# A change to a kernel

A Trainium2 kernel in raw Bass. Each change is traced through the code before it is run; then its result is given, and at the end why.

## The inputs

From the reference program:

~~~python
kernel_name = 'mk_flamingo_gated_d1_seqx_r4_d77ec5'
~~~

The reference program's inputs, by name, type and shape:

~~~text
x: float32 [4, 512, 512]
itok_BxS_13_99985: int32 [4, 512]
ctx_2048: float32 [4, 512, 512]
g_xattn: float32 [1]
g_ffn: float32 [1]
L0_ffn_w_gate: float32 [2048, 512]
L0_ffn_w_up: float32 [2048, 512]
L0_ffn_w_down: float32 [512, 2048]
~~~

## The kernel

This version passes the check below. Parts that the changes do not touch are left out, as marked.

~~~python
from contextlib import ExitStack
import concourse.bass as bass
from concourse import mybir
F32 = mybir.dt.float32
F32R = mybir.dt.float32r
BF16 = mybir.dt.bfloat16
I32 = mybir.dt.int32
ALU = mybir.AluOpType
ACT = mybir.ActivationFunctionType
AX_X = mybir.AxisListType.X
P = 128
T = 2048
D = 512
F = 2048
E = 4
NT = T // P
DC = D // P
FC = F // P
NQ = F // 512
VOCAB = 25000
PER_EXPERT = VOCAB // E
NI = NT + E - 1
N_LEAD = NT - 3
LN_EPS = 1e-5
Q_EPS = 1e-5
QB = 128.0
MAGIC = 12582912.0
HAD_SCALE = float(F) ** -0.5
C_ID, C_H, C_TRI, C_ONE, C_IOTA = 0, P, 2 * P, 3 * P, 4 * P
C_TOK, C_ROW = 5 * P, 5 * P + NT
C_PART, C_N = 5 * P + 2 * NT, 5 * P + 2 * NT + 4
def ds(i, n=1):
    return bass.ds(i, n)
class Steps:
    def __init__(self, eng, sem, base=0):
        self.eng, self.sem, self.base, self.n = eng, sem, base, 0
    def did(self, ins):
        ins.then_inc(self.sem, 1)
        self.n += 1
        return self.n
    def wait(self, number=None):
        self.eng.wait_ge(self.sem, self.base + (self.n if number is None else number))
def gated_moe_bitnet_kernel(nc, x, ids, ctxt, wgate, wup, wdown, gates, consts, out):
    with ExitStack() as persistent:
        def sb(name, shape, dt, stack=persistent):
            return stack.enter_context(nc.sbuf_tensor(name, shape, dt))
        def sem(name):
            return persistent.enter_context(nc.semaphore(name))
        cst = sb("cst", [P, C_N], F32)
        ident = cst[:, C_ID:C_ID + P]
        had = cst[:, C_H:C_H + P]
        ident_bf = sb("ident_bf", [P, P], BF16)
        xs = sb("xs", [P, NT, D], F32)
        wq = sb("wq", [P, 3, DC * F], BF16)
# ... lines 55 to 75 left out
        relu_top = sb("relu_top", [P, 1], F32)
        minus_127 = sb("minus_127", [P, P], BF16)
        down_sum = sb("down_sum", [P, D], BF16)
# ... lines 79 to 83 left out
        up_s = sb("up_s", [P, NT], F32)
# ... lines 85 to 133 left out
        mixed = sb("mixed", [P, 2, FC, P], F32, late)
        mT = sb("mT", [P, 2, 4, P], F32, late)
        y = sb("y", [P, 2, F], F32, late)
        yq = sb("yq", [P, 2, F], BF16, late)
        yqT = sb("yqT", [P, 2, 4, P], BF16, late)
# ... lines 139 to 141 left out
        yrec = sb("yrec", [P, 2], F32, late)
        yqs = sb("yqs", [P, 2], F32, late)
        out_s = sb("out_s", [P, NT], F32, late)
        res = sb("res", [P, 2, D], F32, late)
        late.close()
        bank = [persistent.enter_context(nc.psum_tensor(f"bank{b}", [P, 512], F32)) for b in range(8)]
        ps_xT, ps_h, ps_aT, ps_y, ps_rank, ps_order, ps_wsum = (bank[b] for b in (0, 1, 2, 3, 4, 5, 6))
        ps_gate, ps_up, ps_mT, ps_had, ps_yT, ps_down, ps_xqT = bank[0], (bank[1], bank[2]), *bank[3:8]
        yT_bf = ps_yT[:, :].bitcast(BF16).rearrange("p (b m) -> p b m", m=P)
        xqT_bf = ps_xqT[:, 0:D // 2].bitcast(BF16).rearrange("p (b m) -> p b m", m=P)
        in_small = sem("in_small")
        in_slot = [sem(f"in_slot{c}") for c in range(4)]
        gathered = [sem(f"gathered{t}") for t in range(4)]
# ... lines 155 to 165 left out
        wclip_set, wq_set = sem("wclip_set"), sem("wq_set")
# ... lines 167 to 169 left out
        down_sum_done, down_sum_set, top_set = sem("down_sum_done"), sem("down_sum_set"), sem("top_set")
        xqT_done, xqT_set = sem("xqT_done"), sem("xqT_set")
        gate_done, up_done, sg_set, prod_set = sem("gate_done"), sem("up_done"), sem("sg_set"), sem("prod_set")
        mixed_set, mT_done, mT_set = sem("mixed_set"), sem("mT_done"), sem("mT_set")
        had_done, y_set = sem("had_done"), sem("y_set")
        yqs_set, yround_set, yq_set = sem("yqs_set"), sem("yround_set"), sem("yq_set")
        yT_done, yqT_set, down_done, res_set = sem("yT_done"), sem("yqT_set"), sem("down_done"), sem("res_set")
        stored = [sem("stored0"), sem("stored1")]
        res_free = sem("res_free")
        block = persistent.enter_context(nc.Block())
        W_DRAM = (wgate, wup, wdown)
        @block.sync
        def _(sp):
            sp.dma_start(idt[:, :], ids).then_inc(in_small, 16)
            sp.dma_start(cst[:, :], consts).then_inc(in_small, 16)
            sp.dma_start(gate_in[:, :], gates).then_inc(in_small, 16)
            for e in range(E):
                sp.dma_start(stage[:, e, :], ctxt[:, e, :]).then_inc(in_slot[e], 16)
            for w in range(3):
                for c in range(4):
                    if w == 0:
                        sp.wait_ge(ct_lo_set, c + 1)
                    else:
                        sp.wait_ge(wq_set, 4 * (w - 1) + c + 1)
                    sp.dma_start(stage[:, c, :], W_DRAM[w][:, c, :]).then_inc(in_slot[c], 16)
# ... lines 195 to 201 left out
            def gather(t):
                pool.indirect_dma_start(out=xs[:, t, :], out_offset=None, in_=x,
                                        in_offset=bass.IndirectOffsetOnAxis(ap=order[:, t:t + 1], axis=0),
                                        bounds_check=T - 1).then_inc(gathered[min(t, 3)], 16)
            def item_scale(k, n):
                b = k % 2
                pool.wait_ge(stats_set, k + 1)
                nc.gpsimd.tensor_scalar(item_var[:, b:b + 1], item_mv[:, b, 1:2], 1.0, LN_EPS, ALU.mult,
                                        ALU.add).then_inc(pool_step, 1)
                pool.wait_ge(pool_step, n + 1)
                nc.gpsimd.tensor_tensor(item_rstd[:, b:b + 1], item_var[:, b:b + 1], neg_half[:, :],
                                        ALU.pow).then_inc(rstd_set, 1)
                return n + 1
# ... lines 215 to 223 left out
            def ffn_scale(t, n):
                b = t % 2
                pool.wait_ge(fstats_set, t + 1)
                nc.gpsimd.tensor_scalar(ffn_var[:, b:b + 1], ffn_mv[:, b, 1:2], 1.0, LN_EPS, ALU.mult,
                                        ALU.add).then_inc(pool_step, 1)
                pool.wait_ge(pool_step, n + 1)
                nc.gpsimd.tensor_tensor(ffn_rstd[:, b:b + 1], ffn_var[:, b:b + 1], neg_half[:, :],
                                        ALU.pow).then_inc(pool_step, 1)
                pool.wait_ge(pool_step, n + 2)
                nc.gpsimd.tensor_scalar(ffn_shift[:, b:b + 1], ffn_mv[:, b, 0:1], ffn_rstd[:, b:b + 1], -1.0,
                                        ALU.mult, ALU.mult).then_inc(frstd_set, 1)
                return n + 2
            def ffn_factors(t):
                b = t % 2
                pool.wait_ge(xamax_set, t + 1)
                if t >= 2:
                    pool.wait_ge(sg_set, NQ * (t - 1))
                nc.gpsimd.tensor_scalar(gate_s[:, b:b + 1], xamax[:, b:b + 1], gate_c[:, :], 1.0, ALU.mult, ALU.mult)
                nc.gpsimd.tensor_scalar(up_s[:, t:t + 1], xamax[:, b:b + 1], up_c[:, :], 1.0, ALU.mult,
                                        ALU.mult).then_inc(factors_set, 1)
# ... lines 244 to 263 left out
        def _(pe):
            def f32_transposes(bank_, src, done):
                for c in range(4):
                    last = nc.tensor.transpose(bank_[:, c * P:(c + 1) * P], src(c), ident)
                last.then_inc(done, 1)
# ... lines 269 to 280 left out
            def expert_of(k):
                return pe.value_load(exp_tab[0:1, ds(k)], min_val=0, max_val=E - 1)
            def product(bank_, lhs_hi, lhs_lo, e, done):
                last = None
                for c in range(DC):
                    cols = slice(c * P, (c + 1) * P)
                    for n, (l, r) in enumerate(((lhs_hi, ct_hi), (lhs_hi, ct_lo), (lhs_lo, ct_hi))):
                        last = nc.tensor.matmul(bank_[:, :], l[:, cols], r[:, ds(e * DC + c), :],
                                                start=(c == 0 and n == 0), stop=(c == DC - 1 and n == 2))
                last.then_inc(done, 1)
            def x_transposes(k, b):
                pe.wait_ge(xn_set, k + 1)
                f32_transposes(ps_xT, lambda c: xn[:, b, c * P:(c + 1) * P], xT_done)
            def up_product(k, b, first=False):
                e = expert_of(k)
                pe.wait_ge(xT_hi_set, k + 1)
                pe.wait_ge(xT_lo_set, k + 1)
                if not first:
                    pe.wait_ge(act_set, k)
                product(ps_h, xT_hi[:, :], xT_lo[:, :], e, h_done)
            def a_transposes(k):
                pe.wait_ge(act_set, k + 1)
                f32_transposes(ps_aT, lambda c: act[:, c * P:(c + 1) * P], aT_done)
            def down_product(k):
                e = expert_of(k)
                pe.wait_ge(aT_hi_set, k + 1)
                pe.wait_ge(aT_lo_set, k + 1)
                product(ps_y, aT_hi[:, :], aT_lo[:, :], e, y_done)
# ... lines 309 to 315 left out
            with pe.Fori(0, 3) as w:
                for i in range(6):
                    k = w * 6 + (i + 1)
                    up_product(k, (i + 1) % 2)
                    if i == 2:
                        pe.wait_ge(wabs_set, w * 4 + 4)
                        nc.tensor.matmul(ps_wsum[:, 0:4], cst[:, C_ONE:C_ONE + P],
                                         wabs[:, :], start=True, stop=True).then_inc(wsum_done, 1)
                    x_transposes(k + 1, i % 2)
                    down_product(k - 1)
                    a_transposes(k)
            down_product(NI - 1)
            def x_int_transposes(t, b):
                pe.wait_ge(xq_set, t + 1)
                for c in range(DC):
                    last = nc.tensor.transpose(xqT_bf[:, c, :], xq[:, b, c * P:(c + 1) * P], ident_bf[:, :])
                last.then_inc(xqT_done, 1)
            def body(t, b, gu=True, had_=True, down=True, down_last=True, xt=True):
                for n in range(NQ):
                    y_quarter = down if n >= 2 else down_last
                    m = (n - 2) % NQ
                    q_down = (t - 3) * NQ + (n - 2)
                    if had_:
                        if n % 2 == 0:
                            pe.wait_ge(mixed_set, (t - 2) * 2 + (n // 2 + 1))
                        f32_transposes(ps_mT, lambda c: mixed[:, b, 4 * n + c, :], mT_done)
                    if y_quarter:
                        pe.wait_ge(yq_set, q_down + 1)
                        for g in range(4):
                            block_ = m * 4 + g
                            last = nc.tensor.transpose(yT_bf[:, g, :],
                                                       yq[:, 1 - b if n >= 2 else b, block_ * P:(block_ + 1) * P],
                                                       ident_bf[:, :])
                        last.then_inc(yT_done, 1)
                    if gu:
                        if n == 0:
                            pe.wait_ge(xqT_set, t + 1)
                        q = t * NQ + n
                        if not (isinstance(q, int) and q == 0):
                            pe.wait_ge(sg_set, q)
                        for c in range(DC):
                            last = nc.tensor.matmul(ps_gate[:, :], xqT[:, b, c, :],
                                                    wq[:, 0, c * F + 512 * n:c * F + 512 * (n + 1)],
                                                    start=(c == 0), stop=(c == DC - 1))
                        last.then_inc(gate_done, 1)
                        if not (isinstance(q, int) and q < 2):
                            pe.wait_ge(prod_set, q - 1)
                        for c in range(DC):
                            last = nc.tensor.matmul(ps_up[n % 2][:, :], xqT[:, b, c, :],
                                                    wq[:, 1, c * F + 512 * n:c * F + 512 * (n + 1)],
                                                    start=(c == 0), stop=(c == DC - 1))
                        last.then_inc(up_done, 1)
                    if xt and n == 3:
                        x_int_transposes(t + 1, 1 - b)
                    if had_:
                        q = (t - 2) * NQ + n
                        pe.wait_ge(mT_set, q + 1)
                        if not (isinstance(q, int) and q == 0):
                            pe.wait_ge(y_set, q)
                        for c in range(4):
                            last = nc.tensor.matmul(ps_had[:, c * P:(c + 1) * P], mT[:, n % 2, c, :], had,
                                                    start=True, stop=True)
                        last.then_inc(had_done, 1)
                    if y_quarter:
                        pe.wait_ge(yqT_set, q_down + 1)
                        if m == 0:
                            if not (isinstance(t, int) and t == 3):
                                pe.wait_ge(res_set, t - 3)
                            nc.tensor.matmul(ps_down[:, :], minus_127[:, :], down_sum[:, :], start=True, stop=False)
                        for g in range(4):
                            block_ = m * 4 + g
                            last = nc.tensor.matmul(ps_down[:, :], yqT[:, m % 2, g, :],
                                                    wq[:, 2, block_ * D:(block_ + 1) * D],
                                                    start=False, stop=(m == 3 and g == 3))
                        last.then_inc(down_done, 1)
            pe.wait_ge(id_bf_set, 1)
            x_int_transposes(0, 0)
            pe.wait_ge(wq_set, 12)
            for t in range(4):
                body(t, t % 2, had_=t >= 2, down=t >= 3, down_last=False)
                if t == 0:
                    for g in range(FC):
                        last = nc.tensor.matmul(ps_down[:, :], ident_bf[:, :], wq[:, 2, g * D:(g + 1) * D],
                                                start=(g == 0), stop=(g == FC - 1))
                    last.then_inc(down_sum_done, 1)
                    pe.wait_ge(down_sum_set, 1)
                    pe.wait_ge(top_set, 1)
            with pe.Fori(2, NT // 2 - 1) as pair:
                for b in range(2):
                    t = pair * 2
                    body(t + b, b)
            for t in range(NT - 2, NT + 4):
                body(t, t % 2, gu=t < NT, had_=t < NT + 2, down=t < NT + 3, xt=t < NT - 1)
        @block.scalar
        def _(act_e):
            act_e.wait_ge(in_small, 48)
            nc.scalar.activation(tanh_g[:, :], gate_in[:, :], ACT.Tanh).then_inc(tanh_done, 1)
            nc.scalar.activation(item_var[:, :], gate_in[:, :], ACT.Silu).then_inc(act_step, 1)
            for e in range(E):
                act_e.wait_ge(in_slot[e], 16)
                nc.scalar.activation(ct_hi[:, e * DC:(e + 1) * DC, :].rearrange("p c n -> p (c n)"), stage[:, e, :],
                                     ACT.Copy).then_inc(ct_hi_set, 1)
            def x_upper(k, b):
                act_e.wait_ge(xT_done, k + 1)
                nc.scalar.activation(xT_hi[:, :], ps_xT[:, :], ACT.Copy).then_inc(xT_hi_set, 1)
            def silu_h(k, first=False):
                act_e.wait_ge(h_done, k + 1)
                nc.scalar.activation(sil, ps_h[:, :], ACT.Silu).then_inc(sil_set, 1)
            def a_upper(k):
                act_e.wait_ge(aT_done, k + 1)
                nc.scalar.activation(aT_hi[:, :], ps_aT[:, :], ACT.Copy).then_inc(aT_hi_set, 1)
            def weight_abs(w, c):
                act_e.wait_ge(in_slot[c], w * 16 + 32)
                nc.scalar.activation(wq[:, 2, c * F:(c + 1) * F], stage[:, c, :], ACT.Abs,
                                     accum_out=wabs[:, c:c + 1]).then_inc(wabs_set, 1)
            def weight_round(w, c):
                act_e.wait_ge(wclip_set, w * 4 + (c + 1))
                act_e.wait_ge(ct_hi_set, E)
                nc.scalar.activation(wq[:, ds(w), c * F:(c + 1) * F].rearrange("p a n -> p (a n)"), stage[:, c, :], ACT.Copy,
                                     bias=-MAGIC).then_inc(wq_set, 1)
# ... lines 436 to 452 left out
            def x_int_evacuate(t, b):
                act_e.wait_ge(xqT_done, t + 1)
                nc.scalar.activation(xqT[:, b, :, :], xqT_bf[:, :, :], ACT.Copy).then_inc(xqT_set, 1)
            def to_integers(quarter, b):
                nc.scalar.activation(quarter, quarter, ACT.Copy, bias=MAGIC,
                                     scale=yqs[:, b:b + 1]).then_inc(yround_set, 1)
            def body(t, b, gu=True, had_=True, rnd=True, rnd_last=True, down=True, down_last=True, xt=True):
                for n in range(NQ):
                    if had_:
                        q = (t - 2) * NQ + n
                        act_e.wait_ge(mT_done, q + 1)
                        if not (isinstance(q, int) and q < 2):
                            act_e.wait_ge(had_done, q - 1)
                        nc.scalar.activation(mT[:, n % 2, :, :].rearrange("p c m -> p (c m)"), ps_mT[:, :],
                                             ACT.Copy).then_inc(mT_set, 1)
                    if down if n >= 2 else down_last:
                        q = (t - 3) * NQ + (n - 2)
                        act_e.wait_ge(yT_done, q + 1)
                        if not (isinstance(q, int) and q < 2):
                            act_e.wait_ge(down_done, q - 1)
                        nc.scalar.activation(yqT[:, n % 2, :, :], yT_bf[:, :4, :], ACT.Copy).then_inc(yqT_set, 1)
                    rounding = rnd if n >= 1 else rnd_last
                    m, o = (n - 1) % NQ, 1 - b if n >= 1 else b
                    quarter = y[:, o, 512 * m:512 * (m + 1)]
                    if rounding and n != 1:
                        to_integers(quarter, o)
                    if gu:
                        q = t * NQ + n
                        act_e.wait_ge(gate_done, q + 1)
                        if not (isinstance(q, int) and q < 2):
                            act_e.wait_ge(prod_set, q - 1)
                        if n == 0:
                            act_e.wait_ge(factors_set, t + 1)
                        nc.scalar.activation(sg[:, n % 2, :], ps_gate[:, :], ACT.Silu,
                                             scale=gate_s[:, b:b + 1]).then_inc(sg_set, 1)
                    if rounding and n == 1:
                        act_e.wait_ge(yqs_set, t - 3 + 1)
                        to_integers(quarter, o)
                    if rounding:
                        act_e.wait_ge(yround_set, (t - 3) * NQ + (n - 1) + 1)
                        nc.scalar.activation(yq[:, o, 512 * m:512 * (m + 1)], quarter, ACT.Relu, scale=-1.0,
                                             bias=relu_top[:, :]).then_inc(yq_set, 1)
                    if xt and n == 0:
                        ln_normalise(t + 1, 1 - b)
                    if xt and n == 2:
                        ln_round(t + 1, 1 - b)
                    if xt and n == 3:
                        x_int_evacuate(t + 1, 1 - b)
                    if had_:
                        q = (t - 2) * NQ + n
                        act_e.wait_ge(had_done, q + 1)
                        nc.scalar.activation(y[:, b, 512 * n:512 * (n + 1)], ps_had[:, :], ACT.Copy).then_inc(y_set, 1)
            def ln_normalise(t, b):
                act_e.wait_ge(frstd_set, t + 1)
                act_e.wait_ge(ct_hi_set, E)
                nc.scalar.activation(xn2[:, b, :], xs[:, ds(t), :].rearrange("p a n -> p (a n)"), ACT.Identity,
                                     scale=ffn_rstd[:, b:b + 1], bias=ffn_shift[:, b:b + 1]).then_inc(xn2_set, 1)
            def ln_round(t, b):
                act_e.wait_ge(xqs_set, t + 1)
                nc.scalar.activation(xn2[:, b, :], xn2[:, b, :], ACT.Copy, bias=MAGIC,
                                     scale=xqs[:, b:b + 1]).then_inc(xround_set, 1)
            ln_normalise(0, 0)
            ln_round(0, 0)
            x_int_evacuate(0, 0)
            act_e.wait_ge(top_set, 1)
            for t in range(4):
                body(t, t % 2, had_=t >= 2, rnd=t >= 3, rnd_last=False, down=t >= 3, down_last=False)
                if t == 0:
                    act_e.wait_ge(down_sum_done, 1)
                    nc.scalar.activation(down_sum[:, :], ps_down[:, :], ACT.Copy).then_inc(down_sum_set, 1)
            with act_e.Fori(2, NT // 2 - 1) as pair:
                for b in range(2):
                    t = pair * 2
                    body(t + b, b)
            for t in range(NT - 2, NT + 4):
                body(t, t % 2, gu=t < NT, had_=t < NT + 2, rnd=t < NT + 3, down=t < NT + 3, xt=t < NT - 1)
        @block.vector
        def _(dve):
            tt, ts, stt = nc.vector.tensor_tensor, nc.vector.tensor_scalar, nc.vector.scalar_tensor_tensor
            st = Steps(dve, dve_step)
            dve.wait_ge(in_small, 48)
            for e in range(1, E):
                st.did(ts(member[:, e, :], idt[:, :], float(PER_EXPERT * e), None, ALU.is_ge))
            nc.vector.tensor_copy(ident_bf[:, :], ident).then_inc(id_bf_set, 1)
            st.did(nc.vector.memset(incl[:, :], 1.0))
            st.wait()
# ... lines 539 to 542 left out
            def ct_lower(e):
                dve.wait_ge(ct_hi_set, e + 1)
                hi = ct_hi[:, e * DC:(e + 1) * DC, :].rearrange("p c n -> p (c n)")
                lo = ct_lo[:, e * DC:(e + 1) * DC, :].rearrange("p c n -> p (c n)")
                tt(lo, stage[:, e, :], hi.bitcast(F32), ALU.subtract).then_inc(ct_lo_set, 1)
# ... lines 548 to 617 left out
            L, X = N_LEAD, N_LEAD + E - 1
# ... lines 619 to 630 left out
            def tile_of(k):
                return dve.value_load(tile_tab[0:1, ds(k)], min_val=0, max_val=NT - 1)
            def rows(tau):
                return xs[:, ds(tau), :].rearrange("p a n -> p (a n)")
            def stats(k, b, s):
                tau = tile_of(k)
                s.did(nc.vector.bn_stats(item_stats[:, b, :], rows(tau)))
                s.wait()
                nc.vector.memset(spacer[:, :], 0.0)
                nc.vector.bn_aggr(item_mv[:, b, :], item_stats[:, b, :]).then_inc(stats_set, 1)
            def normalise(k, b):
                tau = tile_of(k)
                dve.wait_ge(rstd_set, k + 1)
                dve.wait_ge(stats_set, k + 1)
                ts(xn[:, b, :], rows(tau), item_mv[:, b, 0:1], item_rstd[:, b:b + 1], ALU.subtract,
                   ALU.mult).then_inc(xn_set, 1)
            def x_lower(k, b):
                dve.wait_ge(xT_hi_set, k + 1)
                tt(xT_lo[:, :], ps_xT[:, :], xT_hi[:, :].bitcast(F32), ALU.subtract).then_inc(xT_lo_set, 1)
            def act_mul(k):
                dve.wait_ge(sil_set, k + 1)
                tt(act, ps_h[:, :], sil, ALU.mult).then_inc(act_set, 1)
            def a_lower(k):
                dve.wait_ge(aT_hi_set, k + 1)
                tt(aT_lo[:, :], ps_aT[:, :], aT_hi[:, :].bitcast(F32), ALU.subtract).then_inc(aT_lo_set, 1)
            def update(k):
                tau = tile_of(k)
                dve.wait_ge(y_done, k + 1)
                stt(rows(tau), ps_y[:, :], weight[:, ds(k)], rows(tau), ALU.mult, ALU.add).then_inc(item_done, 1)
# ... lines 660 to 682 left out
                    def clip_above(c):
                        s.did(ts(stage[:, c, :], stage[:, c, :], wscale[:, ds(w)], 1.0, ALU.mult, ALU.min))
# ... lines 685 to 717 left out
            def ln_stats(t, b, s):
                s.did(nc.vector.bn_stats(ffn_stats[:, b, :], rows(t)))
            def ln_aggregate(t, b, s):
                s.wait()
                nc.vector.memset(spacer[:, :], 0.0)
                nc.vector.bn_aggr(ffn_mv[:, b, :], ffn_stats[:, b, :]).then_inc(fstats_set, 1)
            def ln_max(t, b, s):
                dve.wait_ge(xn2_set, t + 1)
                return s.did(nc.vector.tensor_reduce(xmax[:, b:b + 1], xn2[:, b, :], AX_X, ALU.max,
                                                     apply_absolute_value=True))
            def ln_clip(b, s, max_step):
                s.wait(max_step)
                ts(xamax[:, b:b + 1], xmax[:, b:b + 1], Q_EPS, None, ALU.max).then_inc(xamax_set, 1)
            def ln_reciprocal(t, b, s):
                dve.wait_ge(xamax_set, t + 1)
                return s.did(nc.vector.reciprocal(xrec[:, b:b + 1], xamax[:, b:b + 1]))
            def ln_scale(b, s, reciprocal_step):
                s.wait(reciprocal_step)
                ts(xqs[:, b:b + 1], xrec[:, b:b + 1], QB, None, ALU.mult).then_inc(xqs_set, 1)
            def ln_quantise(t, b):
                dve.wait_ge(xround_set, t + 1)
                ts(xq[:, b, :], xn2[:, b, :], MAGIC, QB - 1, ALU.subtract, ALU.min).then_inc(xq_set, 1)
            def y_max(t, b, n, s):
                dve.wait_ge(y_set, t * NQ + (n + 1))
                return s.did(nc.vector.tensor_reduce(ymax_part[:, b, n:n + 1], y[:, b, 512 * n:512 * (n + 1)], AX_X, ALU.max,
                                              apply_absolute_value=True))
            def y_max_all(b, s, part_step):
                s.wait(part_step)
                return s.did(nc.vector.tensor_reduce(ymax[:, b:b + 1], ymax_part[:, b, :], AX_X, ALU.max))
            def y_clip(t, b, s, max_step):
                dve.wait_ge(factors_set, t + 1)
                s.wait(max_step)
                return s.did(ts(yamax[:, b:b + 1], ymax[:, b:b + 1], up_s[:, ds(t)], Q_EPS, ALU.mult, ALU.max))
            def y_reciprocal(t, b, s, clip_step):
                s.wait(clip_step)
                s.did(ts(out_s[:, ds(t)], yamax[:, b:b + 1], down_c[:, :], None, ALU.mult))
                return s.did(nc.vector.reciprocal(yrec[:, b:b + 1], yamax[:, b:b + 1]))
            def y_scale(t, b, s, reciprocal_step):
                s.wait(reciprocal_step)
                ts(yqs[:, b:b + 1], yrec[:, b:b + 1], up_s[:, ds(t)], QB, ALU.mult, ALU.mult).then_inc(yqs_set, 1)
            def multiply(t, b, n):
                dve.wait_ge(sg_set, t * NQ + (n + 1))
                dve.wait_ge(up_done, t * NQ + (n + 1))
                tt(prod[:, b, 4 * n:4 * n + 4, :].rearrange("p c m -> p (c m)"), ps_up[n % 2][:, :],
                   sg[:, n % 2, :], ALU.mult).then_inc(prod_set, 1)
            def butterfly(b, n, half):
                src = (prod[:, b, :, :], bfly[:, :, :], prod[:, b, :, :], bfly[:, :, :])[n]
                dst = (bfly[:, :, :], prod[:, b, :, :], bfly[:, :, :], mixed[:, b, :, :])[n]
                src, dst = (a.rearrange("p (g two h) m -> p g two (h m)", two=2, h=2 ** n) for a in (src, dst))
                return tt(dst[:, :, half], src[:, :, 0], src[:, :, 1], ALU.subtract if half else ALU.add)
            def finish(t, b):
                dve.wait_ge(down_done, t * NQ + NQ)
                dve.wait_ge(res_free, t + 1)
                stt(res[:, b, :], ps_down[:, :], out_s[:, ds(t)], rows(t), ALU.mult, ALU.add).then_inc(res_set, 1)
            def body(t, b, s, gu=True, bf=True, ym=True, rnd=True, fin=True, ln=True, ln2=True):
                o = 1 - b
                for n in range(NQ):
                    if ln and n == 2:
                        reciprocal_step = ln_reciprocal(t + 1, o, s)
                    if rnd and n == 0:
                        y_step = y_max(t - 3, o, 3, s)
                    if bf:
                        if n == 0:
                            dve.wait_ge(prod_set, (t - 1) * NQ + NQ)
                        else:
                            s.wait(bfly_step)
                        if n == 3:
                            if not (isinstance(t, int) and t < 3):
                                dve.wait_ge(mT_done, (t - 3) * NQ + NQ)
                            butterfly(o, n, 0).then_inc(mixed_set, 1)
                        else:
                            s.did(butterfly(o, n, 0))
                    if rnd and n == 1:
                        y_step = y_reciprocal(t - 3, o, s, y_step)
                    if ln and n == 3:
                        ln_quantise(t + 1, o)
                    if fin and n == 2:
                        finish(t - 4, b)
                    if ln and n == 2:
                        ln_scale(o, s, reciprocal_step)
                    if bf:
                        if n == 3:
                            butterfly(o, n, 1).then_inc(mixed_set, 1)
                        else:
                            bfly_step = s.did(butterfly(o, n, 1))
                    if rnd and n == 0:
                        y_step = y_max_all(o, s, y_step)
                    if rnd and n == 1:
                        y_scale(t - 3, o, s, y_step)
                    if ln and n == 1:
                        max_step = ln_max(t + 1, o, s)
                    if ln2 and n == 3:
                        ln_stats(t + 2, b, s)
                    if ym and n >= 1:
                        y_max(t - 2, b, n - 1, s)
                    if gu:
                        multiply(t, b, n)
                    if ln and n == 1:
                        ln_clip(o, s, max_step)
                    if ln2 and n == 3:
                        ln_aggregate(t + 2, b, s)
                    if rnd and n == 0:
                        y_step = y_clip(t - 3, o, s, y_step)
            def flags(t):
                return dict(gu=t < NT, bf=1 <= t <= NT, ym=2 <= t < NT + 2, rnd=3 <= t < NT + 3, fin=4 <= t,
                            ln=t < NT - 1, ln2=t < NT - 2)
            ln_stats(0, 0, st)
            ln_aggregate(0, 0, st)
# ... lines 826 to 841 left out
                    body(t + b, b, s)
                    assert s.n == per, s.n
            st.n += (NT - 6) * per
            for t in range(NT - 2, NT + 4):
                body(t, t % 2, st, **flags(t))
def constants():
    import numpy as np
    h = np.ones((1, 1), np.float32)
    while len(h) < P:
        h = np.block([[h, h], [h, -h]])
    c = np.zeros((P, C_N), np.float32)
    c[:, C_ID:C_ID + P] = np.eye(P)
    c[:, C_H:C_H + P] = h
    c[:, C_TRI:C_TRI + P] = np.triu(np.ones((P, P)), 1)
    c[:, C_ONE:C_ONE + P] = 1.0
    c[:, C_IOTA:C_IOTA + P] = np.arange(P)
    c[:, C_TOK:C_TOK + NT] = P * np.arange(NT) + np.arange(P)[:, None]
    c[:, C_ROW:C_ROW + NT] = P * np.arange(NT)
    c[:, C_PART] = np.arange(P)
    return c
def kernel(x, itok_BxS_13_99985, ctx_2048, g_xattn, g_ffn, L0_ffn_w_gate, L0_ffn_w_up, L0_ffn_w_down):
# ... lines 863 to 865 left out
    def rows_in_chunks(a, parts):
        return a.reshape(parts, P, -1).transpose(1, 0, 2)
# ... lines 868 to 870 left out
    arrays = {
# ... lines 872 to 877 left out
        "gates_dram": np.tile(np.concatenate([np.asarray(g_xattn), np.asarray(g_ffn)]), (P, 1)),
# ... lines 879 to 882 left out
    aps = [nc.dram_tensor(n, a.shape, mybir.dt.from_np(a.dtype), kind="ExternalInput").ap()
           for n, a in arrays.items()]
    out = nc.dram_tensor("out_dram", (T, D), F32, kind="ExternalOutput").ap()
# ... lines 886 to 889 left out
~~~

## The check

Each version is built for the chip and then run in the instruction-level simulator with its race detector on. The run must end, and the outputs must be finite and agree with the reference within bounds. A version can fail by a data race, a semaphore race, a deadlock, NaN or inf, wrong values, a read of memory that it has not written, or a refusal by the build. The simulator fills memory that was never written with NaN and refuses most reads of bytes that still belong to an earlier tile.

## Change 1, to the kernel above

~~~diff
--- before.py
+++ after.py
@@ -147,8 +147,8 @@
         bank = [persistent.enter_context(nc.psum_tensor(f"bank{b}", [P, 512], F32)) for b in range(8)]
         ps_xT, ps_h, ps_aT, ps_y, ps_rank, ps_order, ps_wsum = (bank[b] for b in (0, 1, 2, 3, 4, 5, 6))
         ps_gate, ps_up, ps_mT, ps_had, ps_yT, ps_down, ps_xqT = bank[0], (bank[1], bank[2]), *bank[3:8]
-        yT_bf = ps_yT[:, :].bitcast(BF16).rearrange("p (b m) -> p b m", m=P)
-        xqT_bf = ps_xqT[:, 0:D // 2].bitcast(BF16).rearrange("p (b m) -> p b m", m=P)
+        yT_bf, xqT_bf = (b_[:, 0:D // 2].bitcast(BF16).rearrange("p (b m) -> p b m", m=P) for b_ in (ps_yT, ps_xqT))
+        end_mT, end_had, end_yT, end_down = (ps_mT, ps_gate), (ps_had, ps_up[0]), (yT_bf, xqT_bf), (ps_down, ps_up[1])
         in_small = sem("in_small")
         in_slot = [sem(f"in_slot{c}") for c in range(4)]
         gathered = [sem(f"gathered{t}") for t in range(4)]
@@ -330,23 +330,38 @@
                 for c in range(DC):
                     last = nc.tensor.transpose(xqT_bf[:, c, :], xq[:, b, c * P:(c + 1) * P], ident_bf[:, :])
                 last.then_inc(xqT_done, 1)
+            def mix_transposes(t, b, n, bank_):
+                if n % 2 == 0:
+                    pe.wait_ge(mixed_set, t * 2 + (n // 2 + 1))
+                f32_transposes(bank_, lambda c: mixed[:, b, 4 * n + c, :], mT_done)
+            def hadamard(t, n, bank_):
+                pe.wait_ge(mT_set, t * NQ + n + 1)
+                for c in range(4):
+                    last = nc.tensor.matmul(bank_[:, c * P:(c + 1) * P], mT[:, n % 2, c, :], had, start=True, stop=True)
+                last.then_inc(had_done, 1)
+            def y_transposes(t, b, m, bank_):
+                pe.wait_ge(yq_set, t * NQ + (m + 1))
+                for g in range(4):
+                    block_ = m * 4 + g
+                    last = nc.tensor.transpose(bank_[:, g, :], yq[:, b, block_ * P:(block_ + 1) * P], ident_bf[:, :])
+                last.then_inc(yT_done, 1)
+            def down_product_int(t, m, bank_):
+                pe.wait_ge(yqT_set, t * NQ + (m + 1))
+                if m == 0:
+                    nc.tensor.matmul(bank_[:, :], minus_127[:, :], down_sum[:, :], start=True, stop=False)
+                for g in range(4):
+                    block_ = m * 4 + g
+                    last = nc.tensor.matmul(bank_[:, :], yqT[:, m % 2, g, :], wq[:, 2, block_ * D:(block_ + 1) * D],
+                                            start=False, stop=(m == 3 and g == 3))
+                last.then_inc(down_done, 1)
             def body(t, b, gu=True, had_=True, down=True, down_last=True, xt=True):
                 for n in range(NQ):
-                    y_quarter = down if n >= 2 else down_last
+                    y_quarter, t_down, b_down = (down, t - 3, 1 - b) if n >= 2 else (down_last, t - 4, b)
                     m = (n - 2) % NQ
-                    q_down = (t - 3) * NQ + (n - 2)
                     if had_:
-                        if n % 2 == 0:
-                            pe.wait_ge(mixed_set, (t - 2) * 2 + (n // 2 + 1))
-                        f32_transposes(ps_mT, lambda c: mixed[:, b, 4 * n + c, :], mT_done)
+                        mix_transposes(t - 2, b, n, ps_mT)
                     if y_quarter:
-                        pe.wait_ge(yq_set, q_down + 1)
-                        for g in range(4):
-                            block_ = m * 4 + g
-                            last = nc.tensor.transpose(yT_bf[:, g, :],
-                                                       yq[:, 1 - b if n >= 2 else b, block_ * P:(block_ + 1) * P],
-                                                       ident_bf[:, :])
-                        last.then_inc(yT_done, 1)
+                        y_transposes(t_down, b_down, m, yT_bf)
                     if gu:
                         if n == 0:
                             pe.wait_ge(xqT_set, t + 1)
@@ -369,43 +384,55 @@
                         x_int_transposes(t + 1, 1 - b)
                     if had_:
                         q = (t - 2) * NQ + n
-                        pe.wait_ge(mT_set, q + 1)
                         if not (isinstance(q, int) and q == 0):
                             pe.wait_ge(y_set, q)
-                        for c in range(4):
-                            last = nc.tensor.matmul(ps_had[:, c * P:(c + 1) * P], mT[:, n % 2, c, :], had,
-                                                    start=True, stop=True)
-                        last.then_inc(had_done, 1)
+                        hadamard(t - 2, n, ps_had)
                     if y_quarter:
-                        pe.wait_ge(yqT_set, q_down + 1)
-                        if m == 0:
-                            if not (isinstance(t, int) and t == 3):
-                                pe.wait_ge(res_set, t - 3)
-                            nc.tensor.matmul(ps_down[:, :], minus_127[:, :], down_sum[:, :], start=True, stop=False)
-                        for g in range(4):
-                            block_ = m * 4 + g
-                            last = nc.tensor.matmul(ps_down[:, :], yqT[:, m % 2, g, :],
-                                                    wq[:, 2, block_ * D:(block_ + 1) * D],
-                                                    start=False, stop=(m == 3 and g == 3))
-                        last.then_inc(down_done, 1)
+                        if m == 0 and not (isinstance(t, int) and t == 3):
+                            pe.wait_ge(res_set, t - 3)
+                        down_product_int(t_down, m, ps_down)
+            def tail():
+                A, B, C = NT - 3, NT - 2, NT - 1
+                for m in (2, 3):
+                    y_transposes(A, A % 2, m, yT_bf)
+                    down_product_int(A, m, ps_down)
+                mix_transposes(C, C % 2, 0, end_mT[0])
+                for n in range(NQ):
+                    if n + 1 < NQ:
+                        if n >= 1:
+                            pe.wait_ge(mT_set, C * NQ + n)
+                        mix_transposes(C, C % 2, n + 1, end_mT[(n + 1) % 2])
+                    pe.wait_ge(y_set, C * NQ + n - 1)
+                    hadamard(C, n, end_had[n % 2])
+                pe.wait_ge(res_set, A + 1)
+                quarters = [(t, m) for t in (B, C) for m in range(NQ)]
+                for i, (t, m) in enumerate(quarters):
+                    if i == 0:
+                        y_transposes(t, t % 2, m, end_yT[0])
+                    if i + 1 < len(quarters):
+                        t_next, m_next = quarters[i + 1]
+                        if i >= 1:
+                            pe.wait_ge(yqT_set, B * NQ + i)
+                        y_transposes(t_next, t_next % 2, m_next, end_yT[(i + 1) % 2])
+                    down_product_int(t, m, end_down[t - B])
             pe.wait_ge(id_bf_set, 1)
+            pe.wait_ge(wq_set, 12)
+            for g in range(FC):
+                last = nc.tensor.matmul(ps_down[:, :], ident_bf[:, :], wq[:, 2, g * D:(g + 1) * D],
+                                        start=(g == 0), stop=(g == FC - 1))
+            last.then_inc(down_sum_done, 1)
             x_int_transposes(0, 0)
-            pe.wait_ge(wq_set, 12)
+            pe.wait_ge(down_sum_set, 1)
+            pe.wait_ge(top_set, 1)
             for t in range(4):
                 body(t, t % 2, had_=t >= 2, down=t >= 3, down_last=False)
-                if t == 0:
-                    for g in range(FC):
-                        last = nc.tensor.matmul(ps_down[:, :], ident_bf[:, :], wq[:, 2, g * D:(g + 1) * D],
-                                                start=(g == 0), stop=(g == FC - 1))
-                    last.then_inc(down_sum_done, 1)
-                    pe.wait_ge(down_sum_set, 1)
-                    pe.wait_ge(top_set, 1)
             with pe.Fori(2, NT // 2 - 1) as pair:
                 for b in range(2):
                     t = pair * 2
                     body(t + b, b)
-            for t in range(NT - 2, NT + 4):
-                body(t, t % 2, gu=t < NT, had_=t < NT + 2, down=t < NT + 3, xt=t < NT - 1)
+            for t in range(NT - 2, NT + 1):
+                body(t, t % 2, gu=t < NT, xt=t < NT - 1)
+            tail()
         @block.scalar
         def _(act_e):
             act_e.wait_ge(in_small, 48)
@@ -453,29 +480,40 @@
             def x_int_evacuate(t, b):
                 act_e.wait_ge(xqT_done, t + 1)
                 nc.scalar.activation(xqT[:, b, :, :], xqT_bf[:, :, :], ACT.Copy).then_inc(xqT_set, 1)
-            def to_integers(quarter, b):
+            def y_round(b, m):
+                quarter = y[:, b, 512 * m:512 * (m + 1)]
                 nc.scalar.activation(quarter, quarter, ACT.Copy, bias=MAGIC,
                                      scale=yqs[:, b:b + 1]).then_inc(yround_set, 1)
+            def mT_evacuate(t, n, bank_):
+                q = t * NQ + n
+                act_e.wait_ge(mT_done, q + 1)
+                if not (isinstance(q, int) and q < 2):
+                    act_e.wait_ge(had_done, q - 1)
+                nc.scalar.activation(mT[:, n % 2, :, :].rearrange("p c m -> p (c m)"), bank_[:, :],
+                                     ACT.Copy).then_inc(mT_set, 1)
+            def yqT_evacuate(t, m, bank_):
+                q = t * NQ + m
+                act_e.wait_ge(yT_done, q + 1)
+                if not (isinstance(q, int) and q < 2):
+                    act_e.wait_ge(down_done, q - 1)
+                nc.scalar.activation(yqT[:, m % 2, :, :], bank_[:, :, :], ACT.Copy).then_inc(yqT_set, 1)
+            def y_evacuate(t, b, n, bank_):
+                act_e.wait_ge(had_done, t * NQ + n + 1)
+                nc.scalar.activation(y[:, b, 512 * n:512 * (n + 1)], bank_[:, :], ACT.Copy).then_inc(y_set, 1)
+            def y_cut(t, b, m):
+                act_e.wait_ge(yround_set, t * NQ + m + 1)
+                nc.scalar.activation(yq[:, b, 512 * m:512 * (m + 1)], y[:, b, 512 * m:512 * (m + 1)], ACT.Relu,
+                                     scale=-1.0, bias=relu_top[:, :]).then_inc(yq_set, 1)
             def body(t, b, gu=True, had_=True, rnd=True, rnd_last=True, down=True, down_last=True, xt=True):
                 for n in range(NQ):
+                    rounding, t_rnd, b_rnd = (rnd, t - 3, 1 - b) if n >= 1 else (rnd_last, t - 4, b)
+                    m = (n - 1) % NQ
                     if had_:
-                        q = (t - 2) * NQ + n
-                        act_e.wait_ge(mT_done, q + 1)
-                        if not (isinstance(q, int) and q < 2):
-                            act_e.wait_ge(had_done, q - 1)
-                        nc.scalar.activation(mT[:, n % 2, :, :].rearrange("p c m -> p (c m)"), ps_mT[:, :],
-                                             ACT.Copy).then_inc(mT_set, 1)
+                        mT_evacuate(t - 2, n, ps_mT)
                     if down if n >= 2 else down_last:
-                        q = (t - 3) * NQ + (n - 2)
-                        act_e.wait_ge(yT_done, q + 1)
-                        if not (isinstance(q, int) and q < 2):
-                            act_e.wait_ge(down_done, q - 1)
-                        nc.scalar.activation(yqT[:, n % 2, :, :], yT_bf[:, :4, :], ACT.Copy).then_inc(yqT_set, 1)
-                    rounding = rnd if n >= 1 else rnd_last
-                    m, o = (n - 1) % NQ, 1 - b if n >= 1 else b
-                    quarter = y[:, o, 512 * m:512 * (m + 1)]
+                        yqT_evacuate(t - 3 if n >= 2 else t - 4, (n - 2) % NQ, yT_bf)
                     if rounding and n != 1:
-                        to_integers(quarter, o)
+                        y_round(b_rnd, m)
                     if gu:
                         q = t * NQ + n
                         act_e.wait_ge(gate_done, q + 1)
@@ -486,12 +524,10 @@
                         nc.scalar.activation(sg[:, n % 2, :], ps_gate[:, :], ACT.Silu,
                                              scale=gate_s[:, b:b + 1]).then_inc(sg_set, 1)
                     if rounding and n == 1:
-                        act_e.wait_ge(yqs_set, t - 3 + 1)
-                        to_integers(quarter, o)
+                        act_e.wait_ge(yqs_set, t_rnd + 1)
+                        y_round(b_rnd, m)
                     if rounding:
-                        act_e.wait_ge(yround_set, (t - 3) * NQ + (n - 1) + 1)
-                        nc.scalar.activation(yq[:, o, 512 * m:512 * (m + 1)], quarter, ACT.Relu, scale=-1.0,
-                                             bias=relu_top[:, :]).then_inc(yq_set, 1)
+                        y_cut(t_rnd, b_rnd, m)
                     if xt and n == 0:
                         ln_normalise(t + 1, 1 - b)
                     if xt and n == 2:
@@ -499,9 +535,21 @@
                     if xt and n == 3:
                         x_int_evacuate(t + 1, 1 - b)
                     if had_:
-                        q = (t - 2) * NQ + n
-                        act_e.wait_ge(had_done, q + 1)
-                        nc.scalar.activation(y[:, b, 512 * n:512 * (n + 1)], ps_had[:, :], ACT.Copy).then_inc(y_set, 1)
+                        y_evacuate(t - 2, b, n, ps_had)
+            def tail():
+                A, B, C = NT - 3, NT - 2, NT - 1
+                y_round(A % 2, 3)
+                yqT_evacuate(A, 2, yT_bf)
+                y_cut(A, A % 2, 3)
+                yqT_evacuate(A, 3, yT_bf)
+                mT_evacuate(C, 0, end_mT[0])
+                for n in range(NQ):
+                    if n + 1 < NQ:
+                        mT_evacuate(C, n + 1, end_mT[(n + 1) % 2])
+                    y_evacuate(C, C % 2, n, end_had[n % 2])
+                for t in (B, C):
+                    for m in range(NQ):
+                        yqT_evacuate(t, m, end_yT[m % 2])
             def ln_normalise(t, b):
                 act_e.wait_ge(frstd_set, t + 1)
                 act_e.wait_ge(ct_hi_set, E)
@@ -512,20 +560,20 @@
                 nc.scalar.activation(xn2[:, b, :], xn2[:, b, :], ACT.Copy, bias=MAGIC,
                                      scale=xqs[:, b:b + 1]).then_inc(xround_set, 1)
             ln_normalise(0, 0)
+            act_e.wait_ge(down_sum_done, 1)
+            nc.scalar.activation(down_sum[:, :], ps_down[:, :], ACT.Copy).then_inc(down_sum_set, 1)
             ln_round(0, 0)
             x_int_evacuate(0, 0)
             act_e.wait_ge(top_set, 1)
             for t in range(4):
                 body(t, t % 2, had_=t >= 2, rnd=t >= 3, rnd_last=False, down=t >= 3, down_last=False)
-                if t == 0:
-                    act_e.wait_ge(down_sum_done, 1)
-                    nc.scalar.activation(down_sum[:, :], ps_down[:, :], ACT.Copy).then_inc(down_sum_set, 1)
             with act_e.Fori(2, NT // 2 - 1) as pair:
                 for b in range(2):
                     t = pair * 2
                     body(t + b, b)
-            for t in range(NT - 2, NT + 4):
-                body(t, t % 2, gu=t < NT, had_=t < NT + 2, rnd=t < NT + 3, down=t < NT + 3, xt=t < NT - 1)
+            for t in range(NT - 2, NT + 1):
+                body(t, t % 2, gu=t < NT, xt=t < NT - 1)
+            tail()
         @block.vector
         def _(dve):
             tt, ts, stt = nc.vector.tensor_tensor, nc.vector.tensor_scalar, nc.vector.scalar_tensor_tensor
@@ -752,9 +800,10 @@
                 s.wait(clip_step)
                 s.did(ts(out_s[:, ds(t)], yamax[:, b:b + 1], down_c[:, :], None, ALU.mult))
                 return s.did(nc.vector.reciprocal(yrec[:, b:b + 1], yamax[:, b:b + 1]))
-            def y_scale(t, b, s, reciprocal_step):
+            def y_scale(t, b, s, reciprocal_step, sign=1):
                 s.wait(reciprocal_step)
-                ts(yqs[:, b:b + 1], yrec[:, b:b + 1], up_s[:, ds(t)], QB, ALU.mult, ALU.mult).then_inc(yqs_set, 1)
+                ts(yqs[:, b:b + 1], yrec[:, b:b + 1], up_s[:, ds(t)], sign * QB, ALU.mult,
+                   ALU.mult).then_inc(yqs_set, 1)
             def multiply(t, b, n):
                 dve.wait_ge(sg_set, t * NQ + (n + 1))
                 dve.wait_ge(up_done, t * NQ + (n + 1))
@@ -765,10 +814,10 @@
                 dst = (bfly[:, :, :], prod[:, b, :, :], bfly[:, :, :], mixed[:, b, :, :])[n]
                 src, dst = (a.rearrange("p (g two h) m -> p g two (h m)", two=2, h=2 ** n) for a in (src, dst))
                 return tt(dst[:, :, half], src[:, :, 0], src[:, :, 1], ALU.subtract if half else ALU.add)
-            def finish(t, b):
+            def finish(t, b, bank_=ps_down):
                 dve.wait_ge(down_done, t * NQ + NQ)
                 dve.wait_ge(res_free, t + 1)
-                stt(res[:, b, :], ps_down[:, :], out_s[:, ds(t)], rows(t), ALU.mult, ALU.add).then_inc(res_set, 1)
+                stt(res[:, b, :], bank_[:, :], out_s[:, ds(t)], rows(t), ALU.mult, ALU.add).then_inc(res_set, 1)
             def body(t, b, s, gu=True, bf=True, ym=True, rnd=True, fin=True, ln=True, ln2=True):
                 o = 1 - b
                 for n in range(NQ):
@@ -818,8 +867,31 @@
                         ln_aggregate(t + 2, b, s)
                     if rnd and n == 0:
                         y_step = y_clip(t - 3, o, s, y_step)
+            def y_integers(t, b, m):
+                quarter = y[:, b, 512 * m:512 * (m + 1)]
+                st.did(ts(quarter, quarter, yqs[:, b:b + 1], MAGIC, ALU.mult, ALU.add))
+                st.wait()
+                ts(yq[:, b, 512 * m:512 * (m + 1)], quarter, MAGIC - (QB - 1), 0.0, ALU.subtract,
+                   ALU.max).then_inc(yq_set, 1)
+            def tail():
+                A, B, C = NT - 3, NT - 2, NT - 1
+                for t in (B, C):
+                    for n in range(NQ):
+                        step = y_max(t, t % 2, n, st)
+                    if t == C:
+                        finish(B, B % 2, end_down[0])
+                    step = y_max_all(t % 2, st, step)
+                    step = y_clip(t, t % 2, st, step)
+                    step = y_reciprocal(t, t % 2, st, step)
+                    y_scale(t, t % 2, st, step, sign=-1)
+                    dve.wait_ge(yqs_set, t + 1)
+                    for m in range(NQ):
+                        y_integers(t, t % 2, m)
+                        if t == B and m == 0:
+                            finish(A, A % 2, end_down[0])
+                finish(C, C % 2, end_down[1])
             def flags(t):
-                return dict(gu=t < NT, bf=1 <= t <= NT, ym=2 <= t < NT + 2, rnd=3 <= t < NT + 3, fin=4 <= t,
+                return dict(gu=t < NT, bf=1 <= t <= NT, ym=2 <= t < NT, rnd=3 <= t, fin=4 <= t,
                             ln=t < NT - 1, ln2=t < NT - 2)
             ln_stats(0, 0, st)
             ln_aggregate(0, 0, st)
@@ -842,8 +914,9 @@
                     body(t + b, b, s)
                     assert s.n == per, s.n
             st.n += (NT - 6) * per
-            for t in range(NT - 2, NT + 4):
+            for t in range(NT - 2, NT + 1):
                 body(t, t % 2, st, **flags(t))
+            tail()
 def constants():
     import numpy as np
     h = np.ones((1, 1), np.float32)
~~~

### Trace

1. The hunks in order, with NT=16, so A=13, B=14, C=15.
 - PSUM views: `yT_bf` shrinks to four blocks. `end_mT` = banks 3, 0; `end_had` = 4, 1; `end_yT` = 5, 7; `end_down` = 6, 2.
 - PE: body pieces become functions. The body ends at t=16 and `tail()` follows. The `down_sum` product moves before `x_int_transposes(0, 0)`.
 - Scalar: the same refactor, with a `tail()`. `down_sum` evacuation sits after `ln_normalise(0,0)`. Rounding stops at tile 13.
 - Vector: `y_scale` gains `sign` and `finish` gains `bank_`. New `y_integers` writes `yq` and increments `yq_set`. `ym` ends at t=15, and `tail()` is added.

2. Start-up. Does the moved `down_sum` product deadlock or touch live data? PE waits `wq_set` 12, writes bank 6, then waits `xq_set` 1 inside `x_int_transposes`. Scalar runs `ln_normalise`, waits `down_sum_done`, copies, and then runs `ln_round`, which leads to `xq_set`. There is no cycle. Bank 6 earlier held `ps_wsum`; its reader lies among lines left out, upstream of the clip that precedes `wq_set` 12. The next write of `ps_down` at t=3 follows `pe.wait_ge(down_sum_set, 1)`.

3. Narrowed view. 256 fp32 columns are 512 bf16 columns, so four blocks; `g` runs 0..3 and `bank_[:, :, :]` matches `yqT[:, m % 2, :, :]`. The widths agree, and the write remains a unit-step transpose of even length.

4. Body at t=16. PE: had of tile 14; down of tile 12 quarters 2,3 (n=0,1) and tile 13 quarters 0,1 (n=2,3). Scalar: rounding of tile 12 quarter 3 at n=0, tile 13 quarters 0,1,2 at n=1,2,3. So `yq_set` stands at 13*4+3 = 55 after the scalar body. PE's tail takes A quarters 2,3 and scalar's tail takes A quarter 3, giving 56. Coverage is complete.

5. PE Hadamard tail. For n=0, `pe.wait_ge(y_set, C * NQ + n - 1)` waits 59, while bank 4's previous result is read by the evacuation that makes `y_set` 60. Is that one short? `hadamard` first waits `mT_set` 61, produced by scalar `mT_evacuate(C, 0)`, queued after `y_evacuate(14, ..., 3)`. The Trainium skill's ScalarE queue is strict FIFO, so 61 follows that read. n=1 writes bank 1; n=2 waits 61, the read of tile 15 quarter 0 from bank 4; n=3 waits 62. All hold.

6. Reused banks 0, 1, 2, 7. Bank 0 was last read by the scalar Silu of tile 15; banks 1 and 2 by `multiply`. `mix_transposes(C, ..., 0)` waits `mixed_set` 31, which vector issues only after `prod_set` 64, itself after `sg_set` 64. Bank 7 was last read by `x_int_evacuate(15)`, and PE waited `xqT_set` 16. For `end_mT`, n=1 rewrites bank 3 after `mT_set` 61; n=2 rewrites bank 0 after 62.

7. Down tail. `pe.wait_ge(res_set, A + 1)` is 14, from `finish(A)`, so bank 6 is free for B. At i=1 the transposes of B quarter 2 rewrite bank 5 after `yqT_set` 57; at i=7 there is no next. `yqT` slots are guarded by `down_done` q-1 on scalar. C uses bank 2, opened by `start=True`. Closed by those waits.

8. Arithmetic of `y_integers`. With `sign=-1`, the first `ts` gives MAGIC - q; subtracting MAGIC - 127 gives 127 - q, and max 0 clips q at 127. The old path gives Relu(-(MAGIC+q) + relu_top). `relu_top`'s fill is left out, but `minus_127` fits 127 - q. The signs agree.

9. Deadlock in the vector tail. For B it waits `y_set` 57..60, made in scalar's body t=16. Then `finish(A)` waits `down_done` 56, which PE reaches without later vector work. For C, `y_set` 64 comes from PE's Hadamards, which precede PE's `res_set` wait. `finish(B)` waits `down_done` 60, needing the four B quarters already issued. The chain moves forward.

10. Buffers of `y_integers`. `yq[:, 0]` was last read by the tile 12 quarter 3 transposes at PE t=16, n=1. `y_set` 60 follows `had_done` 60 from later PE matmuls, and the Trainium skill states that matmuls start and complete in program order. `yqs[:, 0]` was last read by scalar's `y_round` at t=16 n=0, also before `y_set` 60. The data bytes are ordered.

11. The semaphore of `y_integers`. `yq_set` now has two incrementing engines: scalar up to 56, vector from 57. Is scalar's 56th increment ordered before vector's first? Scalar order at the seam: `y_evacuate(14, 0, 3, ...)` making `y_set` 60, then `y_round(A % 2, 3)`, `yqT_evacuate(A, 2, yT_bf)`, which waits `yT_done` 55, then `y_cut(A, A % 2, 3)`. Vector, before `y_integers(B, 0, 0)`: `y_set` 60, `factors_set` 15, its own `st` steps, and `yqs_set` 15, which vector itself raises. The latest scalar event named is `y_set` 60, preceding `y_cut(A, ..., 3)`.

12. Does another wait supply the order? `finish(A, ...)` waits `down_done` 56, which does imply the 56th increment through PE, but the loop runs `y_integers(t, t % 2, m)` first and finishes only afterwards with `if t == B and m == 0`. So the first vector increment is before that wait; the three later quarters and all of C come after it. `finish(12)` in body t=16 waits `down_done` 52, too early. Nothing else orders it.

13. Consequence. PE's `y_transposes(A, A % 2, 3, yT_bf)` waits `yq_set` >= 13*4+4 = 56. From 55, either scalar's `y_cut(A, 3)` or vector's `y_integers(B, 0)` can bring it there. If vector's comes first, PE reads `yq[:, 1]` quarter 3 before it is written. In usual timing scalar's two activations and a cut finish ahead of vector's four maxima tail, scale chain and two passes, so values would probably stay right; but the wait is still one that two different unordered increments can meet.

14. Other shared counts: `yround_set` is incremented by scalar only, up to 56; `yqs_set`, `res_set` and `mixed_set` by vector only; `down_done`, `yT_done` and `had_done` by PE only. `yq_set` alone changes hands.

15. Weighing. Banks, buffers, arithmetic and progress close. The one fault found is the handover of `yq_set` at 55 to 57 between scalar and vector, with `finish(A)` placed one quarter too late to order it. A race detector that follows ordering rather than timing should report it as a semaphore race at PE's wait for 56. The remaining doubt is whether the detector judges unordered increments where the observed order is benign. The forecast is a semaphore race.

Verdict before the run: it fails with a semaphore race (chance of passing: 27 in 100).

### Result

The version failed with a semaphore race.

~~~text
SemaphoreRace: DVE (I-4738) increments semaphore 164:yq_set from 56 to 57 and is not ordered after PE (I-2534)'s wait for it >= 56, which can be met by Activation (I-3362) (incremented it to 56) and also by this update: on hardware the wait may pass after either.
~~~

## Trying a fix

Steps 11 to 13 found it. Activation (I-3362) is scalar's `y_cut` of tile 13 quarter 3, raising `yq_set` to 56; DVE (I-4738) is `y_integers(B, 0, 0)`, raising it to 57; PE (I-2534) is the wait for 56. Vector needs an order after scalar's increment.

~~~diff
--- before.py
+++ after.py
@@ -886,4 +886,5 @@
                     y_scale(t, t % 2, st, step, sign=-1)
                     dve.wait_ge(yqs_set, t + 1)
+                    dve.wait_ge(yq_set, t * NQ)
                     for m in range(NQ):
                         y_integers(t, t % 2, m)
~~~

For tile 14 vector waits for all 56 scalar increments, so its 57th follows every increment that PE's wait counts. Scalar reaches 56 through PE's tile 13 work, which needs no vector tail work, so no cycle arises. For tile 15 the wait for 60 counts vector's own four increments and is met. No memory or count changes. The remaining risk is a second fault hidden behind this message; the banks and buffers recounted in the trace hold. Chance of passing: 88 in 100.

The patched version deadlocked.

~~~text
DeadlockException: Deadlock detected!
simulate(): machine quiescent with 21 timeline(s) still parked — deadlock:
  Core 0: DVE waits for PE, PE waits for DVE.
  The program has branches, so an instruction said to be still to come may never run.
  Core 0: DVE is stuck at I-4761 (EventSemaphore, just before kernel.py:820): down_done (Sem167) is 59 and must be >= 60. PE I-2636 (Matmult, kernel.py:354) would add 1, but comes 7 instructions after I-2628, where PE is stuck; 4 more instructions would add to it.
  Core 0: PE is stuck at I-2628 (Matmult, kernel.py:
~~~

### A second try, on top of the first

The first fault is gone: no semaphore race is reported, and another fault it hid shows. DVE is stuck on `down_done` 60, the wait of `finish(B)`. PE's 60th increment ends `down_product_int(B, 3)`, but at i=3 PE first issues `y_transposes(C, ..., 0)`, which waits for `yq_set` 61. Vector raises 61 in `y_integers(C, ..., 0)`, placed after `finish(B)`: a cycle that change 1 itself wrote, missed by step 9. The message is cut before PE's semaphore; the code gives it. The repair must let vector make 61 before waiting for 60. Placing `finish(B)` after C's first quarter does so, as `finish(A)` already stands in B's, and keeps PE's transposes one quarter ahead. `finish(A)` has no such cycle: `down_product_int(A, 3)` precedes every wait of PE for vector's quarters.

~~~diff
--- before.py
+++ after.py
@@ -879,6 +879,4 @@
                     for n in range(NQ):
                         step = y_max(t, t % 2, n, st)
-                    if t == C:
-                        finish(B, B % 2, end_down[0])
                     step = y_max_all(t % 2, st, step)
                     step = y_clip(t, t % 2, st, step)
@@ -889,6 +887,6 @@
                     for m in range(NQ):
                         y_integers(t, t % 2, m)
-                        if t == B and m == 0:
-                            finish(A, A % 2, end_down[0])
+                        if m == 0:
+                            finish(t - 1, (t - 1) % 2, end_down[0])
                 finish(C, C % 2, end_down[1])
             def flags(t):
~~~

Vector now raises `yq_set` to 61, PE transposes and reaches `down_done` 60, and `finish(B)` proceeds; quarters 62 to 64 follow it. Bank 6 has no writer after tile 14, since tile 15 uses bank 2. The earlier write of `yq[:, 1]` quarter 0 still follows `y_set` 64, hence PE's reads of tile 13. The order of the finishes and their `res_free` waits is unchanged. What is left is a third fault later in the tail or in left-out lines. Chance of passing: 88 in 100.

The patched version passed the check.

The passing run confirms both patches together; it was not run on a chip. They cure both faults: vector's first tile 14 quarter no longer overlaps scalar's last `y_cut`, and `finish(B)` comes one quarter later. The wait for 60 on tile 15 adds nothing. "The repair must let vector make 61 before waiting for 60" is too strong: PE could issue `down_product_int(B, 3, ...)` before C's first `y_transposes`, giving up that lookahead.

## Why change 1 failed

Two rules decide the case. The message gives the first: an update that can also meet a wait has to be ordered after that wait. It is equally safe when ordered after the increments that the wait counted, which is the order that the added `dve.wait_ge(yq_set, t * NQ)` supplies for tile 14. Before the change scalar alone raised `yq_set`, so its program order kept the counts apart.

The second rule concerns progress: where a consumer takes the next item before it finishes the current one, the engine that makes the items may not wait for the current one to be finished before it makes the next. Before the change scalar made every quarter of `yq`, and vector raised `yqs_set` for a tile before it ran `finish` of the tile before, so vector's wait for `down_done` held back no quarter that PE needed to raise that count.

The code shows harm to a chip from the first fault: nothing stops PE from reading A's quarter 3 of `yq` before `y_cut` writes it. How likely that timing is was not run. The second is a cycle of waits in the program itself, whatever the timing.

The trace in hindsight. The forecast of a semaphore race was right. Steps 11 and 12 decided it, with 55, 56 and 57 counted correctly.

Step 9 is false where it says "needing the four B quarters already issued": PE issues the product of the fourth only after C's first transposes, which need a quarter that vector has yet to make. So "The chain moves forward" is false, and so is step 15's "progress close", as is its "The one fault found" if read as the only fault present. The run of the first try showed the deadlock, and the patched version lacks it.

Steps 2 and 8 lean on left-out lines (the `ps_wsum` reader, `relu_top`). The result settles step 15's doubt about benign order.

To carry over. When a tail moves a semaphore's increments from one engine to another, check that the new engine's first increment is ordered after the last wait on the old engine's count, or after the increments that this wait counted. When a consumer takes the next item before it finishes the current one, check that the engine feeding it does not wait for the current item to be finished before it makes the next.
